# Cross-attention with rotary embedding and a top-32 gene feed-forward, per tile

A Trainium2 kernel in raw Bass, and a series of changes to it. Each change is traced through the code, then its result is given.

The kernel takes 16 tiles of 128 rows through five overlapped stages, named `l`, `a`, `b`, `c` and `d`: `run` calls `begin`, then `filling`, then a device loop, then `draining` on each compute engine. The sync queue loads `x` into the six slots of `x_ring` and stores results from the same slots. The tensor engine does transposes and split-precision products into PSUM, the scalar engine copies out the high parts, the vector engine forms most of the low parts, the statistics and the attention residual, and gpsimd does the rotation, the inverse square roots, the low parts of q and k, and the additions of `bout` and of the feed-forward result. The areas `stage_a` and `stage_b` hold raw weights during setup and scratch such as `qk_sb`, `qk_cos` and `qk_sin` afterwards. Semaphores, most with counts per tile, order the hand-overs between engines.

## The inputs

The reference program's inputs, by name, type and shape:

~~~text
x: float32 [16, 128, 512]
ctx_1024: float32 [16, 128, 256]
fside_BxSx2_0: float32 [16, 128, 2]
L0_xattn_Wq: float32 [512, 512]
L0_xattn_Wkv: float32 [256, 1024]
L0_xattn_Wout: float32 [512, 512]
L0_xattn_bout: float32 [512]
L0_ffn_Wc: float32 [1024, 512]
L0_ffn_temperature: float32 []
L0_ffn_genes: float32 [1024, 64]
L0_ffn_Wd: float32 [512, 64]
L0_ffn_Wu: float32 [512, 64]
L0_ffn_norm_w: float32 [512]
L0_ffn_scale: float32 []
~~~

## The kernel

This version passes the check below. Parts that the changes do not touch are left out, as marked.

~~~python
from contextlib import ExitStack
import concourse.bass as bass
from concourse import mybir
P = 128
TILES = 16
DIM, CTX = 512, 256
HEADS, HD = 32, 16
GENES, GD = 1024, 64
TOP = 32
XK, CK, GK = DIM // P, CTX // P, GENES // P
XSLOTS = 6
GROUPS = 4
GH = HEADS // GROUPS
LN_EPS = 1e-5
RMS_EPS = 2.0 ** -23
UNIT = 2048.0
REMOVED = -3.0e38
ROPE_FREQS = [10000.0 ** (-j / 4) for j in range(4)]
TWO_PI_HI, TWO_PI_LO = 6.28125, 6.283185307179586 - 6.28125
f32, f32r = mybir.dt.float32, mybir.dt.float32r
f16, i32 = mybir.dt.float16, mybir.dt.int32
ALU = mybir.AluOpType
ACT = mybir.ActivationFunctionType
def build(nc, x, ctx, pos, wq, wkv, wout, bout, wc, temp, genes, wd, wu, norm_w, scale, out):
    stack = ExitStack()
    with stack:
        def sb(name, shape, dt=f32):
            return stack.enter_context(nc.sbuf_tensor(name, shape, dt))
        def ps(name):
            return stack.enter_context(nc.psum_tensor(name, [P, 1024], f32))
        def sem(name):
            return stack.enter_context(nc.semaphore(name))
# ... lines 33 to 40 left out
        norm_sb = sb("norm_sb", [P, XK])
        wc_scale = sb("wc_scale", [P, XK])
        up_scale = sb("up_scale", [P, XK])
        knob = sb("knob", [P, 4])
        minus_half = sb("minus_half", [P, 1])
        ident = sb("ident", [P, P])
        ident16 = sb("ident16", [P, P], f16)
        pos_raw = sb("pos_raw", [TILES, 2 * P])
        cos_t, sin_t = sb("cos_t", [P, TILES * 8]), sb("sin_t", [P, TILES * 8])
        stage_a = sb("stage_a", [P, 4096])
        stage_b = sb("stage_b", [P, 6144])
        wc_raw = stage_a[:, :].rearrange("p (g d) -> p g d", d=DIM)
        wkv_raw = stage_b[:, 0:2048]
        wq_raw = stage_b[:, 2048:4096]
        wout_raw = stage_b[:, 4096:6144]
        probs = [stage_a[:, 0:1024], stage_a[:, 1024:2048]]
        gene_w = stage_a[:, 2048:3072]
        gene_wT = stage_a[:, 3072:4096]
        qk_sb = stage_b[:, 0:1024]
        qk_cos, qk_sin = stage_b[:, 1024:2048], stage_b[:, 2048:3072]
        logit = stage_b[:, 3072:4096]
        rest = stage_b[:, 4096:5120]
        oT_sb = stage_b[:, 5120:6144]
        x_ring = sb("x_ring", [P, XSLOTS * DIM])
        ctx_sb = sb("ctx_sb", [P, CTX])
        xn = sb("xn", [P, DIM])
# ... lines 67 to 149 left out
        def slot(t):
            if isinstance(t, int):
                return x_ring[:, (t % XSLOTS) * DIM:(t % XSLOTS + 1) * DIM]
            return x_ring[:, bass.ds((t % XSLOTS) * DIM, DIM)]
# ... lines 154 to 157 left out
        def head_major(t, n):
            return t[:, n * DIM:(n + 1) * DIM].rearrange("p (h d) -> p h d", d=HD)
# ... lines 160 to 171 left out
        def first(t):
            return isinstance(t, int) and t == 0
        def hold(eng):
            eng.wait_ge(s_trig, 1)
        def run(eng, begin, filling, iteration, draining):
            begin()
            for i in range(2, 5):
                filling(*(i - n if i >= n else None for n in range(5)))
            with eng.Fori(5, TILES) as i:
                iteration(i, i - 1, i - 2, i - 3, i - 4)
            for i in range(TILES, TILES + 4):
                draining(*(i - n if i - n < TILES else None for n in range(5)))
        @block.sync
        def _(sp):
            def load_x(t):
                if isinstance(t, int):
                    src = x[t]
                else:
                    src = x[bass.ds(t, 1)].rearrange("o p n -> p (o n)")
                sp.dma_start(slot(t), src).then_inc(s_x, 16)
            def load_ctx(t):
                if isinstance(t, int):
                    src = ctx[t]
                else:
                    src = ctx[bass.ds(t, 1)].rearrange("o p n -> p (o n)")
                sp.dma_start(ctx_sb[:], src).then_inc(s_ctx, 16)
            def store(t):
                sp.wait_ge(s_y, t + 1)
                if isinstance(t, int):
                    dst = out[t]
                else:
                    dst = out[bass.ds(t, 1)].rearrange("o p n -> p (o n)")
                sp.dma_start(dst, slot(t)).then_inc(s_out, 16)
            sp.dma_start(pos_raw[:], pos.rearrange("t p c -> t (p c)")).then_inc(s_pos, 16)
            load_x(0)
            load_ctx(0)
            sp.dma_start(wkv_raw, wkv.rearrange("(k p) n -> p k n", p=P)).then_inc(s_wkv, 16)
            sp.dma_start(wc_raw, wc.rearrange("(g p) d -> p g d", p=P)).then_inc(s_wc, 16)
            def next_x(t):
                loaded, stored = (t + 1) * 16, (t + 2 - XSLOTS) * 16
                sp.wait_ge(s_x, loaded)
                if not isinstance(t, int) or t >= XSLOTS:
                    sp.wait_ge(s_out, stored)
                load_x(t + 1)
            def next_ctx(t):
                sp.wait_ge(s_cT, t + 1)
                load_ctx(t + 1)
            def shift(t):
                sp.wait_ge(s_nmT_sb, t + 1)
                for n, row in enumerate((48, 49, 112, 113)):
                    sp.dma_start(qT[row:row + 1, :],
                                 neg_maxT[n * 16:(n + 1) * 16, :]).then_inc(s_shift, 16)
            def iteration(l, a, b, c, d):
                if l is not None and not (isinstance(l, int) and l == TILES - 1):
                    next_x(l)
                if a is not None and not (isinstance(a, int) and a == TILES - 1):
                    next_ctx(a)
                if b is not None:
                    shift(b)
                if d is not None:
                    store(d)
            for i in range(XSLOTS):
                iteration(*(i - n if i >= n else None for n in range(5)))
            with sp.Fori(XSLOTS, TILES - 1) as i:
                iteration(i, i - 1, i - 2, i - 3, i - 4)
            for i in range(TILES - 1, TILES + 4):
                iteration(*(i - n if i - n < TILES else None for n in range(5)))
            sp.wait_ge(s_out, TILES * 16)
        @block.gpsimd
        def _(pool):
            pool.memset(ident[:], 0.0).then_inc(s_pool_setup, 1)
            pool.wait_ge(s_pool_setup, 1)
            pool.affine_select(out=ident[:], in_=ident[:], compare_op=ALU.not_equal, fill=1.0, base=0,
                               pattern=[[-1, P]], channel_multiplier=1).then_inc(s_ident, 1)
            pool.memset(minus_half[:], -0.5).then_inc(s_pool_setup, 1)
            pool.wait_ge(s_pool_setup, 2)
            def ln1(t):
                pool.wait_ge(s_var1, t + 1)
                pool.tensor_tensor(rstd1[:], var1[:], minus_half[:], ALU.pow).then_inc(s_rstd1, 1)
            def add_bout(t):
                hold(pool)
                pool.wait_ge(s_xn, t + 1)
                pool.tensor_tensor(slot(t), slot(t), bout_sb[:], ALU.add).then_inc(s_xb, 1)
            def rope(t, n):
                def halves(m):
                    return m[:, n * DIM:(n + 1) * DIM].rearrange("p (a j) -> p a j", j=8)
                hold(pool)
                pool.wait_ge((s_q_sb, s_k_sb)[n], t + 1)
                if not first(t):
                    pool.wait_ge(s_rot[n], t)
                pool.tensor_tensor(halves(qk_cos), halves(qk_sb), trig(cos_t, t), ALU.mult).then_inc(s_cosm[n], 1)
                pool.tensor_tensor(halves(qk_sin), halves(qk_sb), trig(sin_t, t), ALU.mult).then_inc(s_sinm[n], 1)
            def rope_sum(t, n):
                c = qk_cos[:, n * DIM:(n + 1) * DIM].rearrange("p (two h j) -> p two h j", two=2, j=8)
                s = qk_sin[:, n * DIM:(n + 1) * DIM].rearrange("p (two h j) -> p two h j", two=2, j=8)
                o = turned[:, n * DIM:(n + 1) * DIM].rearrange("p (h two j) -> p h two j", two=2, j=8)
                pool.wait_ge(s_cosm[n], t + 1)
                pool.wait_ge(s_sinm[n], t + 1)
                if not first(t):
                    pool.wait_ge(s_hi[n], t)
                    pool.wait_ge(s_lo[n], t)
                pool.tensor_tensor(o[:, :, 0], c[:, 0], s[:, 1], ALU.subtract)
                pool.tensor_tensor(o[:, :, 1], c[:, 1], s[:, 0], ALU.add).then_inc(s_rot[n], 1)
            def split_lo(t, n):
                pool.wait_ge(s_rot[n], t + 1)
                pool.wait_ge(s_hi[n], t + 1)
                if not first(t):
                    pool.wait_ge(s_tr[2 * n + 1], t)
                to = (q_parts[:, :, 1], k_parts[:, :, 2])[n]
                pool.tensor_tensor(to, head_major(turned, n), (q_parts, k_parts)[n][:, :, 0],
                                   ALU.subtract).then_inc(s_lo[n], 1)
            def ln2(t):
                pool.wait_ge(s_var2, t + 1)
                if not first(t):
                    pool.wait_ge(s_normx, t)
                pool.tensor_tensor(rstd2[:], var2[:], minus_half[:], ALU.pow).then_inc(s_norm2, 1)
            def finish(t):
                hold(pool)
                pool.wait_ge(s_t2, t + 1)
                pool.tensor_tensor(slot(t), slot(t), down[:], ALU.add).then_inc(s_y, 1)
            pool.wait_ge(s_trig, 1)
            def iteration(l, a, b, c, d):
                if a is not None:
                    add_bout(a)
                    rope(a, 1)
                    rope(a, 0)
                    rope_sum(a, 0)
                    rope_sum(a, 1)
                    split_lo(a, 0)
                    split_lo(a, 1)
                if d is not None:
                    finish(d)
                if l is not None:
                    ln1(l)
                if b is not None:
                    ln2(b)
# ... lines 308 to 311 left out
                    rope(a, 0)
                    rope_sum(a, 0)
                    rope_sum(a, 1)
                    split_lo(a, 0)
                    add_bout(a)
                    split_lo(a, 1)
                if d is not None:
                    finish(d)
                if b is not None:
                    ln2(b)
            def begin():
                ln1(0)
                pool.wait_ge(s_split_q, 1)
                rope(0, 1)
                rope_sum(0, 1)
                ln1(1)
                rope(0, 0)
                rope_sum(0, 0)
                split_lo(0, 1)
                split_lo(0, 0)
                pool.wait_ge(s_small, 16 * 4)
                add_bout(0)
            run(pool, begin, filling, iteration, draining)
        @block.scalar
        def _(act):
            act.dma_start(wq_raw, wq.rearrange("(k p) n -> p k n", p=P)).then_inc(s_wq, 16)
            act.dma_start(norm_sb[:], norm_w).then_inc(s_small, 16)
            act.dma_start(knob[:, 0:1], temp.rearrange("(o n) -> o n", o=1).broadcast_to([P, 1])).then_inc(s_small, 16)
            act.dma_start(knob[:, 1:2], scale.rearrange("(o n) -> o n", o=1).broadcast_to([P, 1])).then_inc(s_small, 16)
            act.dma_start(bout_sb[:], bout.rearrange("(o n) -> o n", o=1).broadcast_to([P, DIM])).then_inc(s_small, 16)
            act.dma_start(wout_raw, wout.rearrange("(k p) n -> p k n", p=P)).then_inc(s_wout, 16)
            for half in range(2):
                cols = slice(half * GD, (half + 1) * GD)
                for n, w in enumerate((wd, wu)):
                    act.dma_start(du_raw[:, n, :, cols], w.rearrange("(k p) c -> p k c", p=P)).then_inc(s_du, 16)
                act.dma_start(genes_sb[:, :, cols], genes.rearrange("(g p) c -> p g c", p=P)).then_inc(s_genes, 16)
            act.wait_ge(s_angle, 1)
            nc.scalar.activation(sin_t[:], angle[:, 0], ACT.Sin)
            nc.scalar.activation(cos_t[:], angle[:, 1], ACT.Sin).then_inc(s_trig, 1)
            act.wait_ge(s_wkv, 16)
            for k in range(CK):
                raw = wkv_raw[:, k * 1024:(k + 1) * 1024]
                nc.scalar.activation(wkv_h[:, k, 0:DIM].rearrange("p (two a) -> p two a", two=2),
                                     raw[:, 0:DIM].rearrange("p (a two) -> p two a", two=2), ACT.Copy)
                last = nc.scalar.activation(wkv_h[:, k, DIM:1024], raw[:, DIM:1024], ACT.Copy)
            last.then_inc(s_wkv_h, 1)
            act.wait_ge(s_wq, 16)
            for k in range(XK):
                last = nc.scalar.activation(
                    wq_h[:, k].rearrange("p (two a) -> p two a", two=2),
                    wq_raw[:, k * DIM:(k + 1) * DIM].rearrange("p (a two) -> p two a", two=2),
                    ACT.Copy, scale=0.25)
            last.then_inc(s_wq_h, 1)
            def wout_hi():
                act.wait_ge(s_wout, 16)
                nc.scalar.activation(wout_h[:].rearrange("p k n -> p (k n)"), wout_raw,
                                     ACT.Copy).then_inc(s_wout_h, 1)
            def wcT_hi(k):
                act.wait_ge(s_scales, 1)
                act.wait_ge(s_wcT, k + 1)
                nc.scalar.activation(wcT_h[:, k], wcT_bank[k][:], ACT.Copy,
                                     scale=wc_scale[:, k:k + 1]).then_inc(s_wcT_h, 1)
            def duT_hi():
                act.wait_ge(s_duT, 1)
                nc.scalar.activation(wduT_h[:], score_b[:], ACT.Copy).then_inc(s_duT_h, 1)
            def ctx_hi(t):
                act.wait_ge(s_cT, t + 1)
                if not first(t):
                    act.wait_ge(s_v, t)
                nc.scalar.activation(cT_h[:], dense[:, 512:512 + CTX], ACT.Copy).then_inc(s_cT_h, 1)
            def x_hi(t):
                act.wait_ge(s_xT, t + 1)
                if not first(t):
                    act.wait_ge(s_q, t)
                nc.scalar.activation(xT_h[:], dense[:, 0:DIM], ACT.Copy).then_inc(s_xT_h, 1)
            def read_q(t):
                act.wait_ge(s_q, t + 1)
                if not first(t):
                    act.wait_ge(s_cosm[0], t)
                    act.wait_ge(s_sinm[0], t)
                nc.scalar.activation(qk_sb[:, 0:DIM], dense[:, 0:DIM], ACT.Copy).then_inc(s_q_sb, 1)
            def read_k(t):
                act.wait_ge(s_k, t + 1)
                if not first(t):
                    act.wait_ge(s_cosm[1], t)
                    act.wait_ge(s_sinm[1], t)
                nc.scalar.activation(qk_sb[:, DIM:2 * DIM], dense[:, 512:1024], ACT.Copy).then_inc(s_k_sb, 1)
            def read_v(t):
                act.wait_ge(s_v, t + 1)
                if not first(t):
                    act.wait_ge(s_av[3], t)
                nc.scalar.activation(v_ext[:, :, 0:HD], score_b[:, 0:DIM].rearrange("p (h d) -> p h d", d=HD),
                                     ACT.Copy).then_inc(s_v_sb, 1)
            def split_hi(t, n):
                act.wait_ge(s_rot[n], t + 1)
                if not first(t):
                    act.wait_ge(s_tr[2 * n + 1], t)
                to = (q_parts[:, :, 0:3:2], k_parts[:, :, 0:2])[n]
                nc.scalar.activation(to, head_major(turned, n).unsqueeze(2).broadcast_to([P, HEADS, 2, HD]),
                                     ACT.Copy).then_inc(s_hi[n], 1)
            def read_qkT(t, n):
                act.wait_ge(s_tr[n], t + 1)
# ... lines 414 to 416 left out
                src = dense[:, (n % 2) * 512:(n % 2 + 1) * 512].bitcast(f16)
                nc.scalar.activation(dst, src, ACT.Copy).then_inc(s_trr[n], 1)
            def read_neg_max(t):
                act.wait_ge(s_nmT, t + 1)
                if not first(t):
                    act.wait_ge(s_shift, t * 64)
                nc.scalar.activation(neg_maxT[:], score_a[:, 0:64].bitcast(f16), ACT.Copy).then_inc(s_nmT_sb, 1)
            def exp_group(t, g):
                act.wait_ge(s_st[g], t + 1)
# ... lines 426 to 430 left out
            def read_oT(t, n):
# ... lines 432 to 434 left out
                nc.scalar.activation(oT_sb[:, n * 512:(n + 1) * 512], dense[:, n * 512:(n + 1) * 512],
                                     ACT.Copy).then_inc(s_oT[n], 1)
            def attn_hi(t):
                act.wait_ge(s_aT, t + 1)
                if not first(t):
                    act.wait_ge(s_proj, t)
                nc.scalar.activation(aT_h[:], gene[:, 0:DIM], ACT.Copy).then_inc(s_aT_h, 1)
            def y_hi(t):
                act.wait_ge(s_yT, t + 1)
                if not first(t):
                    act.wait_ge(s_lg[1], t)
                nc.scalar.activation(yT_h[:], gene[:, 0:DIM], ACT.Copy).then_inc(s_yT_h, 1)
            def read_logits(t, n):
                act.wait_ge(s_lg[n], t + 1)
# ... lines 449 to 451 left out
                nc.scalar.activation(logit[:, n * 512:(n + 1) * 512], gene[:, n * 512:(n + 1) * 512],
                                     ACT.Copy).then_inc(s_lgr[n], 1)
            def gene_exp(t):
                act.wait_ge(s_ntop, t + 1)
                if not first(t):
                    act.wait_ge(s_wT[1], t)
                nc.scalar.activation(gene_w, logit, ACT.Exp, bias=neg_top[:]).then_inc(s_gexp, 1)
            def read_wT(t, n):
# ... lines 460 to 462 left out
                nc.scalar.activation(gene_wT[:, n * 512:(n + 1) * 512], gene[:, n * 512:(n + 1) * 512],
                                     ACT.Copy).then_inc(s_wTr[n], 1)
            def e_hi(t):
                act.wait_ge(s_eT, t + 1)
                if not first(t):
                    act.wait_ge(s_upp, t)
                nc.scalar.activation(eT_h[:], gene[:, 0:P], ACT.Copy).then_inc(s_eT_h, 1)
            def tanh(t):
                act.wait_ge(s_dn, t + 1)
# ... lines 472 to 475 left out
            def iteration(l, a, b, c, d):
                if a is not None:
                    ctx_hi(a)
                    x_hi(a)
                if c is not None:
                    y_hi(c)
                if a is not None:
                    read_k(a)
                if b is not None:
                    read_neg_max(b)
                if c is not None:
                    read_logits(c, 0)
                    read_logits(c, 1)
                if a is not None:
                    read_q(a)
                if b is not None:
                    exp_group(b, 0)
                    exp_group(b, 1)
                if d is not None:
                    read_wT(d, 0)
                    read_wT(d, 1)
                if b is not None:
                    exp_group(b, 2)
                    read_oT(b, 0)
                    exp_group(b, 3)
                if d is not None:
                    e_hi(d)
                if a is not None:
                    split_hi(a, 0)
                if b is not None:
                    read_oT(b, 1)
                if a is not None:
                    split_hi(a, 1)
                if d is not None:
                    tanh(d)
                if a is not None:
                    read_qkT(a, 0)
                    read_qkT(a, 1)
                if b is not None:
                    attn_hi(b)
                if a is not None:
                    read_qkT(a, 2)
                if c is not None:
                    gene_exp(c)
                if a is not None:
                    read_qkT(a, 3)
                    read_v(a)
# ... lines 523 to 559 left out
                    tanh(d)
                if a is not None:
                    read_qkT(a, 1)
                if b is not None:
                    attn_hi(b)
                if a is not None:
                    read_qkT(a, 2)
                    read_v(a)
                    read_qkT(a, 3)
                if c is not None:
                    gene_exp(c)
            def begin():
                ctx_hi(0)
                x_hi(0)
                read_k(0)
                wout_hi()
                read_q(0)
                read_v(0)
                wcT_hi(0)
                split_hi(0, 1)
                wcT_hi(1)
                wcT_hi(2)
                split_hi(0, 0)
                wcT_hi(3)
                duT_hi()
                for n in range(4):
                    read_qkT(0, n)
            run(act, begin, filling, iteration, draining)
        @block.vector
        def _(dve):
            steps = [0]
            def step(instruction):
                instruction.then_inc(s_setup, 1)
                steps[0] += 1
                dve.wait_ge(s_setup, steps[0])
# ... lines 595 to 606 left out
            step(nc.vector.tensor_tensor(angle[:, 1], angle[:, 0], angle[:, 2], ALU.max))
            nc.vector.tensor_scalar(angle[:, 1], angle[:, 1], -1.0, 1.5707963, ALU.mult, ALU.add).then_inc(s_angle, 1)
            dve.wait_ge(s_ident, 1)
            nc.vector.tensor_copy(ident16[:], ident[:])
            nc.vector.memset(v_ext[:, :, HD:32], 0.0)
# ... lines 612 to 615 left out
            def scales():
                dve.wait_ge(s_small, 16 * 4)
                step(nc.vector.tensor_scalar(knob[:, 2:3], knob[:, 0:1], 0.1, None, ALU.max))
                step(nc.vector.reciprocal(knob[:, 2:3], knob[:, 2:3]))
                nc.vector.tensor_scalar(wc_scale[:], norm_sb[:], knob[:, 2:3], None, ALU.mult).then_inc(s_scales, 1)
                step(nc.vector.tensor_scalar(up_scale[:], norm_sb[:], knob[:, 1:2], None, ALU.mult))
            def scale_up():
                dve.wait_ge(s_du, 64)
                nc.vector.tensor_tensor(du_raw[:, 1], du_raw[:, 1],
                                        up_scale[:].unsqueeze(2).broadcast_to([P, XK, 2 * GD]),
                                        ALU.mult).then_inc(s_up, 1)
            def wout_lo():
                dve.wait_ge(s_wout_h, 1)
                nc.vector.tensor_tensor(wout_l[:].rearrange("p k n -> p (k n)"), wout_raw,
                                        wout_h[:].rearrange("p k n -> p (k n)").bitcast(f32),
                                        ALU.subtract).then_inc(s_split_out, 1)
            def wcT_lo(k):
                dve.wait_ge(s_wcT_h, k + 1)
                nc.vector.scalar_tensor_tensor(wcT_l[:, k], wcT_bank[k][:], wc_scale[:, k:k + 1],
                                               wcT_h[:, k].bitcast(f32), ALU.mult,
                                               ALU.subtract).then_inc(s_split_wcT, 1)
            def duT_lo():
                dve.wait_ge(s_duT_h, 1)
                nc.vector.tensor_tensor(wduT_l[:], score_b[0:GD, :], wduT_h[0:GD].bitcast(f32),
                                        ALU.subtract).then_inc(s_split_duT, 1)
            def norm1_stats(t):
                hold(dve)
                dve.wait_ge(s_x, (t + 1) * 16)
                nc.vector.bn_stats(bn1[:], slot(t)).then_inc(s_bn1, 1)
                hold(dve)
                dve.wait_ge(s_bn1, t + 1)
                nc.vector.bn_aggr(mv1[:], bn1[:]).then_inc(s_mv1, 1)
                dve.wait_ge(s_mv1, t + 1)
                nc.vector.tensor_scalar(var1[:], mv1[:, 1:2], LN_EPS, None, ALU.add).then_inc(s_var1, 1)
            def norm1_apply(t):
                dve.wait_ge(s_rstd1, t + 1)
                if not first(t):
                    dve.wait_ge(s_xT, t)
                nc.vector.tensor_scalar(xn[:], slot(t), mv1[:, 0:1], rstd1[:], ALU.subtract,
                                        ALU.mult).then_inc(s_xn, 1)
            def ctx_lo(t):
                dve.wait_ge(s_cT_h, t + 1)
                nc.vector.tensor_tensor(cT_l[:], dense[:, 512:512 + CTX], cT_h[:].bitcast(f32),
                                        ALU.subtract).then_inc(s_cT_l, 1)
            def x_lo(t):
                dve.wait_ge(s_xT_h, t + 1)
                nc.vector.tensor_tensor(xT_l[:], dense[:, 0:DIM], xT_h[:].bitcast(f32),
                                        ALU.subtract).then_inc(s_xT_l, 1)
            def group_max(t, g):
                dve.wait_ge(s_sc[g], t + 1)
# ... lines 666 to 670 left out
            def negate_max(t):
# ... lines 672 to 676 left out
                if not first(t):
                    dve.wait_ge(s_nmT, t)
                nc.vector.tensor_scalar(high, maxima, -1.0 / UNIT, None, ALU.mult).then_inc(s_nmh, 1)
                dve.wait_ge(s_nmh, t + 1)
                nc.vector.scalar_tensor_tensor(low, maxima, -1.0 / UNIT, high, ALU.mult, ALU.subtract).then_inc(s_nml, 1)
            def normalise(t):
                o = score_b[:].rearrange("p (h e) -> p h e", e=32)
# ... lines 684 to 688 left out
                nc.vector.tensor_tensor(attn[:].rearrange("p (h d) -> p h d", d=HD), o[:, :, 0:HD],
                                        inv_sum[:].unsqueeze(2).broadcast_to([P, HEADS, HD]),
                                        ALU.mult).then_inc(s_attn, 1)
            def attn_lo(t):
                dve.wait_ge(s_aT_h, t + 1)
                nc.vector.tensor_tensor(aT_l[:], gene[:, 0:DIM], aT_h[:].bitcast(f32),
                                        ALU.subtract).then_inc(s_aT_l, 1)
            def residual(t):
                dve.wait_ge(s_proj, t + 1)
                dve.wait_ge(s_xb, t + 1)
                nc.vector.tensor_tensor(slot(t), gene[:, 512:1024], slot(t), ALU.add).then_inc(s_x1, 1)
            def norm2_stats(t):
                hold(dve)
                dve.wait_ge(s_x1, t + 1)
                nc.vector.bn_stats(bn2[:], slot(t)).then_inc(s_bn2, 1)
                hold(dve)
                dve.wait_ge(s_bn2, t + 1)
                nc.vector.bn_aggr(mv2[:], bn2[:]).then_inc(s_mv2, 1)
                dve.wait_ge(s_mv2, t + 1)
                nc.vector.tensor_scalar(var2[:], mv2[:, 1:2], 1.0 + RMS_EPS, RMS_EPS * LN_EPS, ALU.mult,
                                        ALU.add).then_inc(s_var2, 1)
            def norm2_apply(t):
# ... lines 711 to 713 left out
                nc.vector.tensor_scalar(yn[:], slot(t), mv2[:, 0:1], rstd2[:], ALU.subtract,
                                        ALU.mult).then_inc(s_yn, 1)
            def y_lo(t):
                dve.wait_ge(s_yT_h, t + 1)
                nc.vector.tensor_tensor(yT_l[:], gene[:, 0:DIM], yT_h[:].bitcast(f32),
                                        ALU.subtract).then_inc(s_yT_l, 1)
            def keep_norm(t):
                dve.wait_ge(s_norm2, t + 1)
# ... lines 722 to 742 left out
            def negate_top(t):
                dve.wait_ge(s_top[0], t + 1)
                if not first(t):
                    dve.wait_ge(s_gexp, t)
                nc.vector.tensor_scalar(neg_top[:], top[:, 0:1], -1.0, None, ALU.mult).then_inc(s_ntop, 1)
            def mask(t):
                dve.wait_ge(s_rem[3], t + 1)
# ... lines 750 to 758 left out
                if not first(t):
                    dve.wait_ge(s_t2, t)
                nc.vector.tensor_tensor(up_factor[:], normx[:, 1:2], inv_gene_sum[:], ALU.mult).then_inc(s_upf, 1)
            def e_lo(t):
                dve.wait_ge(s_eT_h, t + 1)
# ... lines 764 to 766 left out
                nc.vector.tensor_tensor(eT_hl[GD:2 * GD], gene[GD:2 * GD, 0:P],
                                        eT_h[GD:2 * GD].bitcast(f32), ALU.subtract).then_inc(s_eT_l, 1)
            def combine(t):
                dve.wait_ge(s_tanh, t + 1)
                dve.wait_ge(s_normx, t + 1)
                nc.vector.scalar_tensor_tensor(down[:], slot(t), normx[:, 0:1], down[:], ALU.subtract,
                                               ALU.mult).then_inc(s_t1, 1)
                dve.wait_ge(s_t1, t + 1)
                dve.wait_ge(s_upp, t + 1)
                dve.wait_ge(s_upf, t + 1)
                nc.vector.scalar_tensor_tensor(down[:], down[:], up_factor[:], gene[:, 512:1024], ALU.mult,
                                               ALU.mult).then_inc(s_t2, 1)
            norm1_stats(0)
            norm1_apply(0)
            dve.wait_ge(s_wkv_h, 1)
            for k in range(CK):
                raw = wkv_raw[:, k * 1024:(k + 1) * 1024]
                nc.vector.tensor_tensor(wkv_l[:, k, 0:DIM].rearrange("p (two a) -> p two a", two=2),
                                        raw[:, 0:DIM].rearrange("p (a two) -> p two a", two=2),
                                        wkv_h[:, k, 0:DIM].bitcast(f32).rearrange("p (two a) -> p two a", two=2),
                                        ALU.subtract)
                last = nc.vector.tensor_tensor(wkv_l[:, k, DIM:1024], raw[:, DIM:1024],
                                               wkv_h[:, k, DIM:1024].bitcast(f32), ALU.subtract)
            last.then_inc(s_split_kv, 1)
            ctx_lo(0)
            dve.wait_ge(s_wq_h, 1)
            for k in range(XK):
                last = nc.vector.scalar_tensor_tensor(
                    wq_l[:, k].rearrange("p (two a) -> p two a", two=2),
                    wq_raw[:, k * DIM:(k + 1) * DIM].rearrange("p (a two) -> p two a", two=2), 0.25,
                    wq_h[:, k].bitcast(f32).rearrange("p (two a) -> p two a", two=2), ALU.mult, ALU.subtract)
            last.then_inc(s_split_q, 1)
            def iteration(l, a, b, c, d):
                if b is not None:
                    group_max(b, 0)
                if c is not None:
                    norm2_apply(c)
                if a is not None:
                    ctx_lo(a)
                if b is not None:
                    group_max(b, 1)
                if c is not None:
                    y_lo(c)
                if b is not None:
                    group_max(b, 2)
                    group_max(b, 3)
                    negate_max(b)
                if d is not None:
                    mask(d)
                if a is not None:
                    x_lo(a)
                if c is not None:
                    find_top(c, 0)
                    remove_top(c, 0)
                    find_top(c, 1)
                    negate_top(c)
                if l is not None:
                    norm1_stats(l)
                if c is not None:
                    remove_top(c, 1)
                    find_top(c, 2)
                if d is not None:
                    e_lo(d)
                if c is not None:
                    remove_top(c, 2)
                    find_top(c, 3)
                if b is not None:
                    normalise(b)
                if d is not None:
                    combine(d)
                if b is not None:
                    attn_lo(b)
                if c is not None:
                    remove_top(c, 3)
                    keep_norm(c)
                if l is not None:
                    norm1_apply(l)
                if b is not None:
                    residual(b)
                    norm2_stats(b)
# ... lines 847 to 880 left out
                if d is not None:
                    combine(d)
                if b is not None:
                    attn_lo(b)
                if c is not None:
                    find_top(c, 3)
                    keep_norm(c)
                    remove_top(c, 3)
                if b is not None:
                    residual(b)
                    norm2_stats(b)
            def begin():
                x_lo(0)
                scales()
                norm1_stats(1)
                wcT_lo(0)
                scale_up()
                norm1_apply(1)
                wcT_lo(1)
                for k in range(2, 4):
                    wcT_lo(k)
                wout_lo()
                duT_lo()
            run(dve, begin, filling, iteration, draining)
        @block.tensor
        def _(pe):
            pe.wait_ge(s_ident, 1)
            pe.wait_ge(s_pos, 16)
            for c in range(2):
# ... lines 910 to 912 left out
            def wcT(k):
                pe.wait_ge(s_wc, 16)
                if k == 3:
                    pe.wait_ge(s_split_wcT, 1)
                for g in range(GK):
                    last = nc.tensor.transpose(wcT_bank[k][:, g * P:(g + 1) * P], wc_raw[:, g, k * P:(k + 1) * P], ident[:])
                last.then_inc(s_wcT, 1)
# ... lines 920 to 938 left out
            def transpose_x(t):
                pe.wait_ge(s_xn, t + 1)
                if not first(t):
                    pe.wait_ge(s_trr[2], t)
                for k in range(XK):
                    last = nc.tensor.transpose(dense[:, k * P:(k + 1) * P], xn[:, k * P:(k + 1) * P], ident[:])
                last.then_inc(s_xT, 1)
            def transpose_ctx(t):
                pe.wait_ge(s_ctx, (t + 1) * 16)
                if not first(t):
                    pe.wait_ge(s_trr[3], t)
                for k in range(CK):
                    last = nc.tensor.transpose(dense[:, 512 + k * P:512 + (k + 1) * P],
                                               ctx_sb[:, k * P:(k + 1) * P], ident[:])
                last.then_inc(s_cT, 1)
            def project_q(t):
                pe.wait_ge(s_xT_h, t + 1)
                pe.wait_ge(s_xT_l, t + 1)
                three_pass(dense[:, 0:512], (xT_h, xT_l), (columns(wq_h, 0), columns(wq_l, 0)),
                           XK).then_inc(s_q, 1)
            def project_k(t):
                pe.wait_ge(s_cT_h, t + 1)
                pe.wait_ge(s_cT_l, t + 1)
                three_pass(dense[:, 512:1024], (cT_h, cT_l), (columns(wkv_h, 0), columns(wkv_l, 0)),
                           CK).then_inc(s_k, 1)
            def project_v(t):
                if not first(t):
                    pe.wait_ge(s_attn, t)
                three_pass(score_b[:, 0:512], (cT_h, cT_l), (columns(wkv_h, 512), columns(wkv_l, 512)),
                           CK).then_inc(s_v, 1)
            def transpose_qk(t, n):
                if n == 0:
# ... lines 971 to 1050 left out
            def project_out(t):
                pe.wait_ge(s_aT_h, t + 1)
                pe.wait_ge(s_aT_l, t + 1)
                if not isinstance(t, int) or t >= 2:
                    pe.wait_ge(s_t2, t - 1)
                three_pass(gene[:, 512:1024], (aT_h, aT_l), (columns(wout_h, 0), columns(wout_l, 0)),
                           XK).then_inc(s_proj, 1)
# ... lines 1058 to 1092 left out
            def iteration(l, a, b, c, d):
                if b is not None:
                    scores(b, 0)
                    scores(b, 1)
                if a is not None:
                    transpose_ctx(a)
                    transpose_x(a)
                if b is not None:
                    scores(b, 2)
                if c is not None:
                    transpose_y(c)
                if a is not None:
                    project_k(a)
                if b is not None:
                    scores(b, 3)
                if c is not None:
                    logits(c, 0)
                if b is not None:
                    transpose_neg_max(b)
                if c is not None:
                    logits(c, 1)
                if a is not None:
                    project_q(a)
                if b is not None:
                    scoresT(b, 0)
                if d is not None:
                    transpose_w(d, 0)
                if b is not None:
                    scoresT(b, 1)
                if d is not None:
                    transpose_w(d, 1)
                if b is not None:
                    values(b, 0)
                    scoresT(b, 2)
                    values(b, 1)
                    scoresT(b, 3)
                if d is not None:
                    express(d)
                if b is not None:
                    values(b, 2)
                    values(b, 3)
                if d is not None:
                    down_up(d)
                if b is not None:
                    transpose_o(b)
                if a is not None:
                    transpose_qk(a, 0)
                    transpose_qk(a, 1)
                if b is not None:
                    transpose_attn(b)
                if a is not None:
                    transpose_qk(a, 2)
                    transpose_qk(a, 3)
                if b is not None:
                    project_out(b)
                if a is not None:
                    project_v(a)
# ... lines 1150 to 1196 left out
                    transpose_o(b)
                if a is not None:
                    transpose_qk(a, 1)
                    transpose_qk(a, 2)
                if b is not None:
                    transpose_attn(b)
                if a is not None:
                    project_v(a)
                    transpose_qk(a, 3)
                if b is not None:
                    project_out(b)
            def begin():
                transpose_ctx(0)
                transpose_x(0)
                pe.wait_ge(s_consts, 1)
                pe.wait_ge(s_split_kv, 1)
                project_k(0)
                pe.wait_ge(s_split_q, 1)
                project_q(0)
                project_v(0)
                wcT(0)
                pe.wait_ge(s_v_sb, 1)
                wcT(1)
                wcT(2)
                wcT(3)
                duT()
                for n in range(4):
                    transpose_qk(0, n)
                pe.wait_ge(s_genes, 32)
                pe.wait_ge(s_split_out, 1)
                pe.wait_ge(s_split_wcT, 4)
                pe.wait_ge(s_split_duT, 1)
            run(pe, begin, filling, iteration, draining)
NAMES = ['x', 'ctx_1024', 'fside_BxSx2_0', 'L0_xattn_Wq', 'L0_xattn_Wkv', 'L0_xattn_Wout', 'L0_xattn_bout',
         'L0_ffn_Wc', 'L0_ffn_temperature', 'L0_ffn_genes', 'L0_ffn_Wd', 'L0_ffn_Wu', 'L0_ffn_norm_w',
         'L0_ffn_scale']
def kernel(**inputs):
# ... lines 1234 to 1238 left out
    for name in NAMES:
# ... lines 1240 to 1244 left out
        args.append(nc.dram_tensor(name + "_dram", a.shape, mybir.dt.from_np(a.dtype), kind="ExternalInput").ap())
    out = nc.dram_tensor("out_dram", (TILES, P, DIM), f32, kind="ExternalOutput").ap()
# ... lines 1247 to 1250 left out
~~~

## The check

Each version is built for the chip and then run in the instruction-level simulator with its race detector on. The run must end, and the outputs must be finite and agree with the reference within bounds. A version can fail by a data race (a PSUM bank conflict among them), a semaphore race, a deadlock, NaN or inf, wrong values, a read of memory that it has not written, or a refusal by the build. The simulator fills memory that was never written with NaN and refuses most reads of bytes that still belong to an earlier tile.

## Change 1, to the kernel above

~~~diff
--- before.py
+++ after.py
@@ -206,7 +206,17 @@
             load_x(0)
             load_ctx(0)
             sp.dma_start(wkv_raw, wkv.rearrange("(k p) n -> p k n", p=P)).then_inc(s_wkv, 16)
+            load_x(1)
             sp.dma_start(wc_raw, wc.rearrange("(g p) d -> p g d", p=P)).then_inc(s_wc, 16)
+            sp.dma_start(bout_sb[:], bout.rearrange("(o n) -> o n", o=1).broadcast_to([P, DIM])).then_inc(s_small, 16)
+            sp.dma_start(wout_raw, wout.rearrange("(k p) n -> p k n", p=P)).then_inc(s_wout, 16)
+            for n, w in enumerate((wd, wu)):
+                for half in range(2):
+                    sp.dma_start(du_raw[:, n, :, half * GD:(half + 1) * GD],
+                                 w.rearrange("(k p) c -> p k c", p=P)).then_inc(s_du, 16)
+            for half in range(2):
+                sp.dma_start(genes_sb[:, :, half * GD:(half + 1) * GD],
+                             genes.rearrange("(g p) c -> p g c", p=P)).then_inc(s_genes, 16)
             def next_x(t):
                 loaded, stored = (t + 1) * 16, (t + 2 - XSLOTS) * 16
                 sp.wait_ge(s_x, loaded)
@@ -222,7 +232,7 @@
                     sp.dma_start(qT[row:row + 1, :],
                                  neg_maxT[n * 16:(n + 1) * 16, :]).then_inc(s_shift, 16)
             def iteration(l, a, b, c, d):
-                if l is not None and not (isinstance(l, int) and l == TILES - 1):
+                if l is not None and not (isinstance(l, int) and (l == 0 or l == TILES - 1)):
                     next_x(l)
                 if a is not None and not (isinstance(a, int) and a == TILES - 1):
                     next_ctx(a)
@@ -289,7 +299,6 @@
                 hold(pool)
                 pool.wait_ge(s_t2, t + 1)
                 pool.tensor_tensor(slot(t), slot(t), down[:], ALU.add).then_inc(s_y, 1)
-            pool.wait_ge(s_trig, 1)
             def iteration(l, a, b, c, d):
                 if a is not None:
                     add_bout(a)
@@ -338,13 +347,6 @@
             act.dma_start(norm_sb[:], norm_w).then_inc(s_small, 16)
             act.dma_start(knob[:, 0:1], temp.rearrange("(o n) -> o n", o=1).broadcast_to([P, 1])).then_inc(s_small, 16)
             act.dma_start(knob[:, 1:2], scale.rearrange("(o n) -> o n", o=1).broadcast_to([P, 1])).then_inc(s_small, 16)
-            act.dma_start(bout_sb[:], bout.rearrange("(o n) -> o n", o=1).broadcast_to([P, DIM])).then_inc(s_small, 16)
-            act.dma_start(wout_raw, wout.rearrange("(k p) n -> p k n", p=P)).then_inc(s_wout, 16)
-            for half in range(2):
-                cols = slice(half * GD, (half + 1) * GD)
-                for n, w in enumerate((wd, wu)):
-                    act.dma_start(du_raw[:, n, :, cols], w.rearrange("(k p) c -> p k c", p=P)).then_inc(s_du, 16)
-                act.dma_start(genes_sb[:, :, cols], genes.rearrange("(g p) c -> p g c", p=P)).then_inc(s_genes, 16)
             act.wait_ge(s_angle, 1)
             nc.scalar.activation(sin_t[:], angle[:, 0], ACT.Sin)
             nc.scalar.activation(cos_t[:], angle[:, 1], ACT.Sin).then_inc(s_trig, 1)
@@ -639,10 +641,10 @@
                 nc.vector.tensor_tensor(wduT_l[:], score_b[0:GD, :], wduT_h[0:GD].bitcast(f32),
                                         ALU.subtract).then_inc(s_split_duT, 1)
             def norm1_stats(t):
-                hold(dve)
+                dve.wait_ge(s_ident, 1)
                 dve.wait_ge(s_x, (t + 1) * 16)
                 nc.vector.bn_stats(bn1[:], slot(t)).then_inc(s_bn1, 1)
-                hold(dve)
+                dve.wait_ge(s_ident, 1)
                 dve.wait_ge(s_bn1, t + 1)
                 nc.vector.bn_aggr(mv1[:], bn1[:]).then_inc(s_mv1, 1)
                 dve.wait_ge(s_mv1, t + 1)
~~~

The change moves the `bout`, `wout`, `wd`, `wu` and `genes` loads to the sync queue, issues `load_x(1)` during setup, and alters early waits on `s_trig` in gpsimd and `norm1_stats`. Two things are to be checked: whether `s_x` at 16 proves that tile 0 has landed in `x_ring`, and whether every read of `cos_t` and `sin_t` in `rope` still follows `s_trig`.

`load_x(0)` and `load_x(1)` both go out on the sync queue and both end in `.then_inc(s_x, 16)`. Between them stand two other loads and no `wait_ge`; `next_x(0)`, which waited for `s_x` at 16 before loading tile 1, is now skipped by `l == 0`. Both loads can therefore be in flight. The Trainium skill's page "DMA: Bandwidth & Descriptors" states that each participating engine adds its own +1, and that two DMAs in flight on one semaphore can fill each other's count. Fifteen +1s from tile 0 and one from tile 1 make 16 while the last share of tile 0 is outstanding. `norm1_stats(0)` waits for (0 + 1) * 16 = 16 and then lets `bn_stats` read `slot(0)`.

The two multiplies in `rope` that read `cos_t` and `sin_t` stand behind `hold(pool)`, which is `eng.wait_ge(s_trig, 1)`, so that place holds.

The wait on `s_x` at 16 can be met by either load, and the statistics of tile 0 can be taken over partitions that have not arrived.

Verdict: it fails with a semaphore race.

Result: the version failed with a semaphore race.

~~~text
SemaphoreRace: DVE (I-1056) waits for semaphore $129 x_loaded >= 16, which can be met by SP (I-53) (incremented it to 16) and also by SP (I-56) (incremented it to 32): on hardware the wait may pass after either.
~~~

## Change 2, to the kernel above

~~~diff
--- before.py
+++ after.py
@@ -206,7 +206,18 @@
             load_x(0)
             load_ctx(0)
             sp.dma_start(wkv_raw, wkv.rearrange("(k p) n -> p k n", p=P)).then_inc(s_wkv, 16)
+            sp.wait_ge(s_x, 16)
+            load_x(1)
             sp.dma_start(wc_raw, wc.rearrange("(g p) d -> p g d", p=P)).then_inc(s_wc, 16)
+            sp.dma_start(bout_sb[:], bout.rearrange("(o n) -> o n", o=1).broadcast_to([P, DIM])).then_inc(s_small, 16)
+            sp.dma_start(wout_raw, wout.rearrange("(k p) n -> p k n", p=P)).then_inc(s_wout, 16)
+            for n, w in enumerate((wd, wu)):
+                for half in range(2):
+                    sp.dma_start(du_raw[:, n, :, half * GD:(half + 1) * GD],
+                                 w.rearrange("(k p) c -> p k c", p=P)).then_inc(s_du, 16)
+            for half in range(2):
+                sp.dma_start(genes_sb[:, :, half * GD:(half + 1) * GD],
+                             genes.rearrange("(g p) c -> p g c", p=P)).then_inc(s_genes, 16)
             def next_x(t):
                 loaded, stored = (t + 1) * 16, (t + 2 - XSLOTS) * 16
                 sp.wait_ge(s_x, loaded)
@@ -222,7 +233,7 @@
                     sp.dma_start(qT[row:row + 1, :],
                                  neg_maxT[n * 16:(n + 1) * 16, :]).then_inc(s_shift, 16)
             def iteration(l, a, b, c, d):
-                if l is not None and not (isinstance(l, int) and l == TILES - 1):
+                if l is not None and not (isinstance(l, int) and (l == 0 or l == TILES - 1)):
                     next_x(l)
                 if a is not None and not (isinstance(a, int) and a == TILES - 1):
                     next_ctx(a)
@@ -289,7 +300,6 @@
                 hold(pool)
                 pool.wait_ge(s_t2, t + 1)
                 pool.tensor_tensor(slot(t), slot(t), down[:], ALU.add).then_inc(s_y, 1)
-            pool.wait_ge(s_trig, 1)
             def iteration(l, a, b, c, d):
                 if a is not None:
                     add_bout(a)
@@ -321,14 +331,14 @@
                     ln2(b)
             def begin():
                 ln1(0)
-                pool.wait_ge(s_split_q, 1)
+                pool.wait_ge(s_split_kv, 1)
+                rope(0, 0)
+                rope_sum(0, 0)
+                ln1(1)
                 rope(0, 1)
                 rope_sum(0, 1)
-                ln1(1)
-                rope(0, 0)
-                rope_sum(0, 0)
+                split_lo(0, 0)
                 split_lo(0, 1)
-                split_lo(0, 0)
                 pool.wait_ge(s_small, 16 * 4)
                 add_bout(0)
             run(pool, begin, filling, iteration, draining)
@@ -338,23 +348,9 @@
             act.dma_start(norm_sb[:], norm_w).then_inc(s_small, 16)
             act.dma_start(knob[:, 0:1], temp.rearrange("(o n) -> o n", o=1).broadcast_to([P, 1])).then_inc(s_small, 16)
             act.dma_start(knob[:, 1:2], scale.rearrange("(o n) -> o n", o=1).broadcast_to([P, 1])).then_inc(s_small, 16)
-            act.dma_start(bout_sb[:], bout.rearrange("(o n) -> o n", o=1).broadcast_to([P, DIM])).then_inc(s_small, 16)
-            act.dma_start(wout_raw, wout.rearrange("(k p) n -> p k n", p=P)).then_inc(s_wout, 16)
-            for half in range(2):
-                cols = slice(half * GD, (half + 1) * GD)
-                for n, w in enumerate((wd, wu)):
-                    act.dma_start(du_raw[:, n, :, cols], w.rearrange("(k p) c -> p k c", p=P)).then_inc(s_du, 16)
-                act.dma_start(genes_sb[:, :, cols], genes.rearrange("(g p) c -> p g c", p=P)).then_inc(s_genes, 16)
             act.wait_ge(s_angle, 1)
             nc.scalar.activation(sin_t[:], angle[:, 0], ACT.Sin)
             nc.scalar.activation(cos_t[:], angle[:, 1], ACT.Sin).then_inc(s_trig, 1)
-            act.wait_ge(s_wkv, 16)
-            for k in range(CK):
-                raw = wkv_raw[:, k * 1024:(k + 1) * 1024]
-                nc.scalar.activation(wkv_h[:, k, 0:DIM].rearrange("p (two a) -> p two a", two=2),
-                                     raw[:, 0:DIM].rearrange("p (a two) -> p two a", two=2), ACT.Copy)
-                last = nc.scalar.activation(wkv_h[:, k, DIM:1024], raw[:, DIM:1024], ACT.Copy)
-            last.then_inc(s_wkv_h, 1)
             act.wait_ge(s_wq, 16)
             for k in range(XK):
                 last = nc.scalar.activation(
@@ -362,6 +358,14 @@
                     wq_raw[:, k * DIM:(k + 1) * DIM].rearrange("p (a two) -> p two a", two=2),
                     ACT.Copy, scale=0.25)
             last.then_inc(s_wq_h, 1)
+            def split_wkv():
+                act.wait_ge(s_wkv, 16)
+                for k in range(CK):
+                    raw = wkv_raw[:, k * 1024:(k + 1) * 1024]
+                    nc.scalar.activation(wkv_h[:, k, 0:DIM].rearrange("p (two a) -> p two a", two=2),
+                                         raw[:, 0:DIM].rearrange("p (a two) -> p two a", two=2), ACT.Copy)
+                    last = nc.scalar.activation(wkv_h[:, k, DIM:1024], raw[:, DIM:1024], ACT.Copy)
+                last.then_inc(s_wkv_h, 1)
             def wout_hi():
                 act.wait_ge(s_wout, 16)
                 nc.scalar.activation(wout_h[:].rearrange("p k n -> p (k n)"), wout_raw,
@@ -569,17 +573,18 @@
                 if c is not None:
                     gene_exp(c)
             def begin():
+                x_hi(0)
                 ctx_hi(0)
-                x_hi(0)
+                split_wkv()
+                read_q(0)
                 read_k(0)
                 wout_hi()
-                read_q(0)
                 read_v(0)
+                split_hi(0, 0)
                 wcT_hi(0)
+                wcT_hi(1)
                 split_hi(0, 1)
-                wcT_hi(1)
                 wcT_hi(2)
-                split_hi(0, 0)
                 wcT_hi(3)
                 duT_hi()
                 for n in range(4):
@@ -639,10 +644,10 @@
                 nc.vector.tensor_tensor(wduT_l[:], score_b[0:GD, :], wduT_h[0:GD].bitcast(f32),
                                         ALU.subtract).then_inc(s_split_duT, 1)
             def norm1_stats(t):
-                hold(dve)
+                dve.wait_ge(s_ident, 1)
                 dve.wait_ge(s_x, (t + 1) * 16)
                 nc.vector.bn_stats(bn1[:], slot(t)).then_inc(s_bn1, 1)
-                hold(dve)
+                dve.wait_ge(s_ident, 1)
                 dve.wait_ge(s_bn1, t + 1)
                 nc.vector.bn_aggr(mv1[:], bn1[:]).then_inc(s_mv1, 1)
                 dve.wait_ge(s_mv1, t + 1)
~~~

The change moves weight loads to the sync queue, loads tile 1 of `x` early, relaxes `s_trig` waits, and puts q before k in the scalar and gpsimd openings. Two things are to be checked: whether `rope(0, 0)` writes `qk_sin` only after `wq_raw` has been read, and whether `split_wkv`, placed behind `x_hi(0)` and `ctx_hi(0)`, leaves no cycle of waits.

`qk_sin` is `stage_b[:, 2048:3072]`, inside `wq_raw` at 2048:4096, and `rope(0, 0)` writes its columns 2048:2560. `wq_raw` is read by the scalar `wq_h` loop and, after `dve.wait_ge(s_wq_h, 1)`, by the vector `wq_l` loop, whose last instruction raises `s_split_q`. The tensor engine passes `pe.wait_ge(s_split_q, 1)` before `project_q(0)`. That raises `s_q`, `read_q(0)` waits for it and raises `s_q_sb`, and `rope(0, 0)` waits for that. The chain puts the write behind every read, although, of the two split semaphores, gpsimd itself waits only on `s_split_kv`.

`x_hi(0)` and `ctx_hi(0)` need `s_xT` and `s_cT`, from transposes whose vector input, `norm1_apply(0)`, stands before `dve.wait_ge(s_wkv_h, 1)`. So `split_wkv` runs, and the vector engine goes on to `ctx_lo(0)`, the `wq_l` loop and `x_lo(0)`. `project_k(0)` and `project_q(0)` then have their operands, and both reads follow. `ln1(1)` needs `norm1_stats(1)`, which the vector engine reaches before `wcT_lo(0)`. Both `split_hi` calls get `s_rot`, and no circle forms. The early `load_x(1)` stands behind `sp.wait_ge(s_x, 16)`, so it is not in flight together with `load_x(0)`.

Verdict: it passes the check.

Result: the version passed the check.

## Change 3, on top of change 2

~~~diff
--- before.py
+++ after.py
@@ -331,14 +331,14 @@
                     ln2(b)
             def begin():
                 ln1(0)
-                pool.wait_ge(s_split_kv, 1)
+                pool.wait_ge(s_split_q, 1)
+                rope(0, 1)
+                rope_sum(0, 1)
+                ln1(1)
                 rope(0, 0)
                 rope_sum(0, 0)
-                ln1(1)
-                rope(0, 1)
-                rope_sum(0, 1)
+                split_lo(0, 1)
                 split_lo(0, 0)
-                split_lo(0, 1)
                 pool.wait_ge(s_small, 16 * 4)
                 add_bout(0)
             run(pool, begin, filling, iteration, draining)
@@ -351,6 +351,13 @@
             act.wait_ge(s_angle, 1)
             nc.scalar.activation(sin_t[:], angle[:, 0], ACT.Sin)
             nc.scalar.activation(cos_t[:], angle[:, 1], ACT.Sin).then_inc(s_trig, 1)
+            act.wait_ge(s_wkv, 16)
+            for k in range(CK):
+                raw = wkv_raw[:, k * 1024:(k + 1) * 1024]
+                nc.scalar.activation(wkv_h[:, k, 0:DIM].rearrange("p (two a) -> p two a", two=2),
+                                     raw[:, 0:DIM].rearrange("p (a two) -> p two a", two=2), ACT.Copy)
+                last = nc.scalar.activation(wkv_h[:, k, DIM:1024], raw[:, DIM:1024], ACT.Copy)
+            last.then_inc(s_wkv_h, 1)
             act.wait_ge(s_wq, 16)
             for k in range(XK):
                 last = nc.scalar.activation(
@@ -358,14 +365,6 @@
                     wq_raw[:, k * DIM:(k + 1) * DIM].rearrange("p (a two) -> p two a", two=2),
                     ACT.Copy, scale=0.25)
             last.then_inc(s_wq_h, 1)
-            def split_wkv():
-                act.wait_ge(s_wkv, 16)
-                for k in range(CK):
-                    raw = wkv_raw[:, k * 1024:(k + 1) * 1024]
-                    nc.scalar.activation(wkv_h[:, k, 0:DIM].rearrange("p (two a) -> p two a", two=2),
-                                         raw[:, 0:DIM].rearrange("p (a two) -> p two a", two=2), ACT.Copy)
-                    last = nc.scalar.activation(wkv_h[:, k, DIM:1024], raw[:, DIM:1024], ACT.Copy)
-                last.then_inc(s_wkv_h, 1)
             def wout_hi():
                 act.wait_ge(s_wout, 16)
                 nc.scalar.activation(wout_h[:].rearrange("p k n -> p (k n)"), wout_raw,
@@ -573,18 +572,17 @@
                 if c is not None:
                     gene_exp(c)
             def begin():
+                ctx_hi(0)
                 x_hi(0)
-                ctx_hi(0)
-                split_wkv()
-                read_q(0)
                 read_k(0)
                 wout_hi()
+                read_q(0)
                 read_v(0)
+                wcT_hi(0)
+                split_hi(0, 1)
+                wcT_hi(1)
+                wcT_hi(2)
                 split_hi(0, 0)
-                wcT_hi(0)
-                wcT_hi(1)
-                split_hi(0, 1)
-                wcT_hi(2)
                 wcT_hi(3)
                 duT_hi()
                 for n in range(4):
~~~

The change returns the scalar and gpsimd openings to k before q, with the `wkv_h` split ahead of the `wq_h` split, and keeps the sync-queue loads. Two things are to be checked: whether `rope(0, 1)` writes `qk_sin` only after the reads of `wq_raw` have finished, and whether the order of `read_k(0)`, `read_q(0)` and the `split_hi` calls leaves no cycle of waits.

`rope(0, 1)` writes columns 512:1024 of `qk_sin`, which are `stage_b[:, 2560:3072]`, the `k` = 1 slice of `wq_raw`. The scalar `wq_h` loop reads that slice before it raises `s_wq_h`. The vector `wq_l` loop waits for `s_wq_h`, reads the slice, and raises `s_split_q` on its `k` = 3 instruction; the vector queue is strict FIFO. `pool.wait_ge(s_split_q, 1)` stands before `rope(0, 1)`, so both reads are over.

The `wkv_h` and `wq_h` loops precede the scalar `begin`. `project_k(0)` needs `s_split_kv`, `s_cT_h` and `s_cT_l`; `project_q(0)` needs `s_split_q`, `s_xT_h` and `s_xT_l`, and `x_lo(0)` opens the vector `begin`. None of these needs `read_k(0)` or `read_q(0)`. `split_hi(0, 1)` needs `s_rot[1]`, which follows `s_k_sb` from `read_k(0)`. `wcT(1)` needs `s_v_sb`, raised by the earlier `read_v(0)`. `split_hi(0, 0)` needs `rope_sum(0, 0)`, behind `ln1(1)`, which needs `norm1_stats(1)`; the vector engine runs that before `wcT_lo(0)`. The order closes no circle.

Verdict: it passes the check.

Result: the version passed the check.

## Change 4, to the kernel above

~~~diff
--- before.py
+++ after.py
@@ -289,7 +289,6 @@
                 hold(pool)
                 pool.wait_ge(s_t2, t + 1)
                 pool.tensor_tensor(slot(t), slot(t), down[:], ALU.add).then_inc(s_y, 1)
-            pool.wait_ge(s_trig, 1)
             def iteration(l, a, b, c, d):
                 if a is not None:
                     add_bout(a)
~~~

The change removes the gpsimd engine's single wait on `s_trig` that stood before its `iteration` and `begin` functions. Two things are to be checked: whether every read of `cos_t` and `sin_t` in `rope` is still ordered after `s_trig`, and whether `ln1(0)` has its inputs `var1` and `minus_half` complete without that wait.

`hold(eng)` is `eng.wait_ge(s_trig, 1)`. In `rope` the line `hold(pool)` stands ahead of the two multiplies that take `trig(cos_t, t)` and `trig(sin_t, t)`. The scalar engine writes `sin_t`, then `cos_t`, and the second activation carries `.then_inc(s_trig, 1)`. The Trainium skill's page "PSUM — Partial Sum Buffer" gives that engine a strict FIFO queue, so a count of 1 covers both tables. `rope_sum` reads only the products. Each read of the tables has its own wait.

`ln1(0)` reads `var1` and `minus_half`. The memset of `minus_half` takes `s_pool_setup` from 1 to 2, and `pool.wait_ge(s_pool_setup, 2)` stands before `ln1(0)` on the same engine. `var1` is written by the last instruction of `norm1_stats(0)`, which raises `s_var1` to 1, and `ln1(0)` waits for 0 + 1 = 1. `norm1_stats(0)` itself calls `hold(dve)` before `bn_stats`, so `s_var1` at 1 already follows `s_trig` at 1. Both inputs are complete, and the removed line ordered nothing that these waits leave open.

Verdict: it passes the check.

Result: the version passed the check.

## Change 5, on top of change 2

~~~diff
--- before.py
+++ after.py
@@ -50,8 +50,8 @@
         stage_a = sb("stage_a", [P, 4096])
         stage_b = sb("stage_b", [P, 6144])
         wc_raw = stage_a[:, :].rearrange("p (g d) -> p g d", d=DIM)
-        wkv_raw = stage_b[:, 0:2048]
-        wq_raw = stage_b[:, 2048:4096]
+        wq_raw = stage_b[:, 0:2048]
+        wkv_raw = stage_b[:, 2048:4096]
         wout_raw = stage_b[:, 4096:6144]
         probs = [stage_a[:, 0:1024], stage_a[:, 1024:2048]]
         gene_w = stage_a[:, 2048:3072]
@@ -895,7 +895,6 @@
                     residual(b)
                     norm2_stats(b)
             def begin():
-                x_lo(0)
                 scales()
                 norm1_stats(1)
                 wcT_lo(0)
@@ -1211,13 +1210,13 @@
                 if b is not None:
                     project_out(b)
             def begin():
+                transpose_x(0)
                 transpose_ctx(0)
-                transpose_x(0)
                 pe.wait_ge(s_consts, 1)
+                pe.wait_ge(s_split_q, 1)
+                project_q(0)
                 pe.wait_ge(s_split_kv, 1)
                 project_k(0)
-                pe.wait_ge(s_split_q, 1)
-                project_q(0)
                 project_v(0)
                 wcT(0)
                 pe.wait_ge(s_v_sb, 1)
~~~

The change swaps the `stage_b` columns of `wq_raw` and `wkv_raw`, takes `x_lo(0)` out of the vector `begin`, and puts q before k in the tensor `begin`. Two things are to be checked: whether `rope(0, 0)` writes `qk_sin` only after `wkv_raw` has been read, and whether `s_xT_l` reaches the count that `project_q(0)` waits for.

`wkv_raw` now lies at `stage_b[:, 2048:4096]`, and `rope(0, 0)` writes `qk_sin` at columns 2048:2560. Ahead of `rope(0, 0)` the gpsimd `begin` passes `pool.wait_ge(s_split_kv, 1)`, raised by the last `wkv_l` subtraction, and that loop itself waits for `s_wkv_h` from `split_wkv`. Both readers are done, so this place holds.

`s_xT_l` is raised in `x_lo`, and `project_q(0)` waits for it at 1. The vector stream now runs `norm1_apply(0)`, the `wkv_l` loop, `ctx_lo(0)`, the `wq_l` loop, then `scales()`, `norm1_stats(1)` and `wcT_lo(0)`; `run` calls `filling` only after `begin()`. The count is still 0 when the vector engine reaches `wcT_lo(0)`.

There it waits for `s_wcT_h` at 1, from `wcT_hi(0)`. On the scalar engine that call stands behind `read_q(0)`, which waits for `s_q` at 1. `s_q` comes from `project_q(0)`, which the tensor engine holds with `s_xT_l` at 0 of 1. Vector waits for scalar, scalar for tensor and tensor for vector, so the circle is closed.

Verdict: it deadlocks.

Result: the version deadlocked.

~~~text
DeadlockException: Deadlock detected!
simulate(): machine quiescent with 38 timeline(s) still parked — deadlock:
  core 0 I-1094: parked on SemWait { wait: SyncWait { sync_type: semaphore, id: 128, ant_name: Some("wcT_h_done"), wait_mode: sem_ge_imm, wait_value: Some(1), wait_reg: None }, receive_overhead_ns: 7 }
  core 0 I-1096: parked on DeviceAcquire { device: Engine { engine: DVE, component: WAIT_STAGE }, role: OTHER, parts: DeviceParts { mask: 65535, mode: 0 } }
  core 0 I-1098: parked on DeviceAcquire { device: Engine { engine: DVE, component: WAIT_STAGE }, role: OTHER, parts: DeviceParts { mask: 65535, mode: 0 } }
  core 0 I-1802: parked on DeviceAcquire { device: Engine { engine: PE, component: WAIT_STAGE }, role: OTHER, parts: DeviceParts { mask: 65535, mode: 0 } }
[cut]
~~~

## Change 6, on top of change 3

~~~diff
--- before.py
+++ after.py
@@ -300,6 +300,7 @@
                 hold(pool)
                 pool.wait_ge(s_t2, t + 1)
                 pool.tensor_tensor(slot(t), slot(t), down[:], ALU.add).then_inc(s_y, 1)
+            pool.wait_ge(s_trig, 1)
             def iteration(l, a, b, c, d):
                 if a is not None:
                     add_bout(a)
@@ -642,10 +643,10 @@
                 nc.vector.tensor_tensor(wduT_l[:], score_b[0:GD, :], wduT_h[0:GD].bitcast(f32),
                                         ALU.subtract).then_inc(s_split_duT, 1)
             def norm1_stats(t):
-                dve.wait_ge(s_ident, 1)
+                hold(dve)
                 dve.wait_ge(s_x, (t + 1) * 16)
                 nc.vector.bn_stats(bn1[:], slot(t)).then_inc(s_bn1, 1)
-                dve.wait_ge(s_ident, 1)
+                hold(dve)
                 dve.wait_ge(s_bn1, t + 1)
                 nc.vector.bn_aggr(mv1[:], bn1[:]).then_inc(s_mv1, 1)
                 dve.wait_ge(s_mv1, t + 1)
~~~

The change puts back the gpsimd engine's wait on `s_trig` before `begin` and makes `norm1_stats` call `hold(dve)` in place of waiting on `s_ident`. Two things are to be checked: whether `s_trig` can be reached without any work queued behind these waits, and whether `bn_stats` in `norm1_stats` reads each `x_ring` slot only after its load has landed.

`s_trig` is raised by the `cos_t` activation. Ahead of it on the scalar engine stand four loads, `act.wait_ge(s_angle, 1)` and the `sin_t` activation. The vector engine raises `s_angle` in its setup, before `norm1_stats(0)` and so before any `hold(dve)`. The tensor engine opens with waits on `s_ident` and `s_pos`. The first comes from `affine_select`, which gpsimd issues ahead of the restored `pool.wait_ge(s_trig, 1)`, and the second from the first sync load. Neither restored wait stands in front of the work that feeds `s_trig`.

`norm1_stats(t)` keeps `dve.wait_ge(s_x, (t + 1) * 16)` directly before `bn_stats`. `load_x(0)` brings `s_x` to 16, and `sp.wait_ge(s_x, 16)` stands before `load_x(1)`, which brings it to 32. `next_x(t)` waits for (t + 1) * 16 before `load_x(t + 1)`, and `l == 0` is skipped because tile 1 has its load already. One `x` load is outstanding at a time, so (t + 1) * 16 is met only when tiles 0 to t have landed in full.

Verdict: it passes the check.

Result: the version passed the check.

## Change 7, to the kernel above

~~~diff
--- before.py
+++ after.py
@@ -890,7 +890,6 @@
                     residual(b)
                     norm2_stats(b)
             def begin():
-                x_lo(0)
                 scales()
                 norm1_stats(1)
                 wcT_lo(0)
@@ -1206,13 +1205,13 @@
                 if b is not None:
                     project_out(b)
             def begin():
+                transpose_x(0)
                 transpose_ctx(0)
-                transpose_x(0)
                 pe.wait_ge(s_consts, 1)
+                pe.wait_ge(s_split_q, 1)
+                project_q(0)
                 pe.wait_ge(s_split_kv, 1)
                 project_k(0)
-                pe.wait_ge(s_split_q, 1)
-                project_q(0)
                 project_v(0)
                 wcT(0)
                 pe.wait_ge(s_v_sb, 1)
~~~

The change takes `x_lo(0)` out of the vector `begin` and makes the tensor `begin` run `transpose_x(0)` before `transpose_ctx(0)` and `project_q(0)` before `project_k(0)`. Two things are to be checked: whether `s_xT_l` reaches the count that `project_q(0)` waits for, and whether the scalar order of `ctx_hi(0)`, `x_hi(0)`, `read_k(0)` and `read_q(0)` forms no cycle with the tensor order.

`project_q(0)` waits for `s_xT_h` and `s_xT_l` at 1, and `s_xT_l` is raised in `x_lo`. The vector stream now runs `norm1_apply(0)`, the `wkv_l` loop, `ctx_lo(0)`, the `wq_l` loop, then `scales()`, `norm1_stats(1)` and `wcT_lo(0)`; `run` calls `filling` only after `begin()`. When the vector engine reaches `wcT_lo(0)`, `s_xT_l` is 0.

The scalar `begin` runs `ctx_hi(0)` and `x_hi(0)`, which need only the two transposes, and then `read_k(0)`, which needs `project_k(0)`. `project_q(0)`, now ahead of `project_k(0)`, needs `x_hi(0)` but nothing from `read_k(0)`. The exchanged order makes no circle by itself.

The missing count does. The tensor engine stands at `project_q(0)` with `s_xT_l` at 0 of 1, so `project_k(0)` never raises `s_k`. The scalar engine stands at `read_k(0)` with `s_k` at 0 of 1, ahead of `wcT_hi(0)`. The vector engine stands at `wcT_lo(0)` with `s_wcT_h` at 0 of 1, ahead of everything that `filling` holds. The scalar engine waits for the tensor engine, the vector engine for the scalar engine and the tensor engine for the vector engine.

Verdict: it deadlocks.

Result: the version deadlocked.

~~~text
DeadlockException: Deadlock detected!
simulate(): machine quiescent with 37 timeline(s) still parked — deadlock:
  core 0 I-1095: parked on SemWait { wait: SyncWait { sync_type: semaphore, id: 128, ant_name: Some("wcT_h_done"), wait_mode: sem_ge_imm, wait_value: Some(1), wait_reg: None }, receive_overhead_ns: 7 }
  core 0 I-1097: parked on DeviceAcquire { device: Engine { engine: DVE, component: WAIT_STAGE }, role: OTHER, parts: DeviceParts { mask: 65535, mode: 0 } }
  core 0 I-1099: parked on DeviceAcquire { device: Engine { engine: DVE, component: WAIT_STAGE }, role: OTHER, parts: DeviceParts { mask: 65535, mode: 0 } }
  core 0 I-1803: parked on DeviceAcquire { device: Engine { engine: PE, component: WAIT_STAGE }, role: OTHER, parts: DeviceParts { mask: 65535, mode: 0 } }
[cut]
~~~

## Change 8, to the kernel above

~~~diff
--- before.py
+++ after.py
@@ -362,6 +362,14 @@
                     wq_raw[:, k * DIM:(k + 1) * DIM].rearrange("p (a two) -> p two a", two=2),
                     ACT.Copy, scale=0.25)
             last.then_inc(s_wq_h, 1)
+            def split_wkv():
+                act.wait_ge(s_wkv, 16)
+                for k in range(CK):
+                    raw = wkv_raw[:, k * 1024:(k + 1) * 1024]
+                    nc.scalar.activation(wkv_h[:, k, 0:DIM].rearrange("p (two a) -> p two a", two=2),
+                                         raw[:, 0:DIM].rearrange("p (a two) -> p two a", two=2), ACT.Copy)
+                    last = nc.scalar.activation(wkv_h[:, k, DIM:1024], raw[:, DIM:1024], ACT.Copy)
+                last.then_inc(s_wkv_h, 1)
             def wout_hi():
                 act.wait_ge(s_wout, 16)
                 nc.scalar.activation(wout_h[:].rearrange("p k n -> p (k n)"), wout_raw,
@@ -569,17 +577,18 @@
                 if c is not None:
                     gene_exp(c)
             def begin():
+                x_hi(0)
                 ctx_hi(0)
-                x_hi(0)
+                split_wkv()
+                read_q(0)
                 read_k(0)
                 wout_hi()
-                read_q(0)
                 read_v(0)
+                split_hi(0, 0)
                 wcT_hi(0)
+                wcT_hi(1)
                 split_hi(0, 1)
-                wcT_hi(1)
                 wcT_hi(2)
-                split_hi(0, 0)
                 wcT_hi(3)
                 duT_hi()
                 for n in range(4):
~~~

The change defines `split_wkv`, calls it in the scalar `begin` after `x_hi(0)` and `ctx_hi(0)`, and puts q before k there. Two things are to be checked: whether every scalar write of `wkv_h` is ordered against its reads by the vector engine and `project_k(0)`, and whether the gpsimd order, `rope(0, 1)` before `rope(0, 0)`, forms no cycle with the scalar order.

The scalar loop before `begin` still fills `wkv_h` and raises `s_wkv_h` to 1, and `split_wkv` fills it again. The vector engine passes `dve.wait_ge(s_wkv_h, 1)` after the first fill and reads `wkv_h` in the `wkv_l` loop, right behind `norm1_apply(0)`. Between the two fills the scalar engine waits on `s_wq`, `s_xT`, `s_cT` and `s_wkv`. `s_xT` follows `s_xn`, so it covers the vector engine through `norm1_apply(0)` only; the others cover a transpose and two loads. The second write of `wkv_h[:, k, 0:DIM]` at `k` = 0 is unordered against the vector read. `project_k(0)` is exposed too, but it waits for `s_split_kv`, behind that read.

On gpsimd, `rope(0, 1)` and `rope(0, 0)` need `s_k_sb` and `s_q_sb`, both raised before `split_hi(0, 0)`, and `ln1(1)` needs `norm1_stats(1)`, ahead of `wcT_lo(0)`. No circle forms.

Both fills copy the same unchanged `wkv_raw`, so both write equal values; the check's rule against unordered writes is what breaks.

Verdict: it fails with a data race.

Result: the version failed with a data race.

~~~text
RaceCondition: Single-core race (core 0)
WRITE(wkv_h) without proper synchronization with prior op READ(wkv_h) which is DVE instruction #22, but this WRITE is only synchronized with DVE instructions through #21.
Prior Instruction I-1072 : DVE TensorTensor wait:S[wkv_h_done]>=1 out=[dt.float32r@wkv_l_set:[[2048, 128], [1, 512]]] in=[dt.float32@stage_b_set:[[6144, 128], [1, 2], [2, 256]], dt.float32@wkv_h_set:[[2048, 128], [1, 512]]] op=AluOpType.subtract 
Current Instruction I-512 : ACT Activation wait:S[wkv_in]>=16 out=[dt.float32r@wkv_h_set:[[2048, 128], [1, 512]]] in=[dt.float32@stage_b_set:[[6144, 128], [1, 2], [2, 256]], 0, 1, 0] func=ActivationFunctionType.Copy 
~~~
